# A change to a kernel

A Trainium2 kernel in raw Bass. Each change is traced through the code before it is run; then its result is given, and at the end why.

## The inputs

The reference program's inputs, by name, type and shape:

~~~text
x: float32 [4, 1024, 256]
ctx_1024: float32 [4, 77, 256]
L0_attn_Wq: float32 [256, 256]
L0_attn_Wk: float32 [256, 256]
L0_attn_Wv: float32 [256, 256]
L0_attn_Wb: float32 [256, 4]
L0_attn_conv_q_w: float32 [256, 4]
L0_attn_conv_k_w: float32 [256, 4]
L0_attn_conv_v_w: float32 [256, 4]
L0_attn_local_w: float32 [256, 7]
L0_attn_mid_w: float32 [256, 25]
L0_attn_r_w1: float32 [312, 624]
L0_attn_r_b1: float32 [624]
L0_attn_r_w2: float32 [624, 16]
L0_attn_r_b2: float32 [16]
L0_attn_mix_w: float32 [4, 64]
L0_attn_onorm_w: float32 [64]
L0_attn_Wo: float32 [256, 256]
L0_xattn_wq: float32 [256, 256]
L0_xattn_wk: float32 [256, 256]
L0_xattn_wv: float32 [256, 256]
L0_xattn_wo: float32 [256, 256]
L0_xattn_rel_bias: float32 [32, 16]
L0_ffn_w1: float32 [1024, 256]
L0_ffn_b1: float32 [1024]
L0_ffn_w2: float32 [256, 1024]
L0_ffn_b2: float32 [256]
L1_attn_k: float32 [2048, 256]
L1_attn_v: float32 [2048, 256]
L1_xattn_g_norm: float32 [256]
L1_xattn_null_kv: float32 [2, 64]
L1_xattn_Wq: float32 [256, 1024]
L1_xattn_Wkv: float32 [256, 2048]
L1_xattn_q_scale: float32 [64]
L1_xattn_k_scale: float32 [64]
L1_xattn_Wout: float32 [1024, 256]
L1_xattn_g_out: float32 [256]
L1_ffn_signatures_raw: float32 [64, 256]
L1_ffn_knot_values: float32 [8]
L1_ffn_temperature: float32 [1]
L1_ffn_compress_w1: float32 [256, 64]
L1_ffn_compress_b1: float32 [64]
L1_ffn_compress_w2: float32 [64, 2]
L1_ffn_compress_b2: float32 [2]
L1_ffn_spline_w1: float32 [64, 2, 16]
L1_ffn_spline_b1: float32 [64, 16]
L1_ffn_spline_w2: float32 [64, 16, 1]
L1_ffn_spline_b2: float32 [64, 1]
L1_ffn_directions: float32 [64, 256]
L1_ffn_norm_gamma: float32 [256]
L1_ffn_norm_beta: float32 [256]
L1_ffn_output_scale: float32 [1]
~~~

## The kernel

This version passes the check below. Parts that the changes do not touch are left out, as marked.

~~~python
from contextlib import ExitStack
import numpy as np
import concourse.bass as bass
from concourse import mybir
F32 = mybir.dt.float32
BF16 = mybir.dt.bfloat16
I32 = mybir.dt.int32
ALU = mybir.AluOpType
ACT = mybir.ActivationFunctionType
X = mybir.AxisListType.X
P = 128
NB = 4
D = 256
ND = D // P
L = 1024
NT = L // P
G = NB * P
H = 4
DH = D // H
NOUT = 4
# ... lines 21 to 25 left out
NF = 2 * NOUT + 6
RH = 2 * (D + NF * H)
RM = 125
RC = -(-RH // RM)
# ... lines 30 to 39 left out
FC = FF // P
BANK = 2048
BC = BANK // P
NTL = 64
# ... lines 44 to 54 left out
class Steps:
    def __init__(self, eng, own, counts):
        self.eng, self.own, self.counts, self.past = eng, own, counts, []
    def __call__(self, ins, signal=None, lag=0):
# ... lines 59 to 63 left out
        if len(self.past) > lag:
            self.eng.wait_ge(*self.past[-1 - lag])
# ... lines 66 to 81 left out
def decoder(nc, A, out, upto):
    ctx = ExitStack()
    with ctx:
        def sb(name, shape, dt=F32, c=ctx):
            return c.enter_context(nc.sbuf_tensor(name, shape, dt))
        def sem(name):
            return ctx.enter_context(nc.semaphore(name))
        PS = ctx.enter_context(nc.psum_tensor("PS", [P, 8, 512], F32))
        biasrow = nc.dram_tensor("biasrow", (XH, BROW), F32).ap()
        counts = {}
        ident = sb("ident", [P, P])
# ... lines 93 to 103 left out
        rw1 = sb("rw1", [P, ND, RH])
        rw1f = sb("rw1f", [NF * H, RH])
# ... lines 106 to 141 left out
        S = sb("S", [P, NB, 2, P])
        xa = sb("xa", [P, NB, D])
        xb = sb("xb", [P, NB, D])
        xT = sb("xT", [P, ND, G])
# ... lines 146 to 150 left out
        pool_step, act_step, dve_step = sem("pool_step"), sem("act_step"), sem("dve_step")
        set_pool, set_act, set_dve = sem("set_pool"), sem("set_act"), sem("set_dve")
        loaded, init_done = sem("loaded"), sem("init_done")
        loop_sems = [pool_step, act_step, dve_step]
        def lsem(name):
            s = sem(name)
            loop_sems.append(s)
            return s
        def chunks(a):
            return a.rearrange("(c p) n -> p c n", p=P)
        def row(name, n, parts=P):
            return A[name].rearrange("(a n) -> a n", a=1).broadcast_to([parts, n])
        load_list = [
            (ident[:, :], A["c_ident"]), (maskU[:, :], A["c_maskU"]), (maskI[:, :], A["c_maskI"]),
            (mask1[:, :], A["c_mask1"]), (pairs[:, :, :], A["c_pairs"]), (twohead[:, :], A["c_twohead"]),
            (firsts[:, :], A["c_firsts"]),
            (wbeta[:, :, :], chunks(A["L0_attn_Wb"])),
            (convw[:, 0:2, :], chunks(A["L0_attn_conv_q_w"])), (convw[:, 2:4, :], chunks(A["L0_attn_conv_k_w"])),
            (convw[:, 4:6, :], chunks(A["L0_attn_conv_v_w"])),
            (localw[:, :, :], chunks(A["L0_attn_local_w"])), (midw[:, :, :], chunks(A["L0_attn_mid_w"])),
            (rw1[:, :, :], chunks(A["L0_attn_r_w1"][0:D, :])), (rw1f[:, :], A["L0_attn_r_w1"][D:, :]),
            (rw2[0:RM, 0:RC - 1, :], A["L0_attn_r_w2"][0:RM * (RC - 1), :].rearrange("(c p) n -> p c n", p=RM)),
            (rw2[0:RH - RM * (RC - 1), RC - 1, :], A["L0_attn_r_w2"][RM * (RC - 1):RH, :]),
            (rb1[0:RM, 0:RC - 1], A["L0_attn_r_b1"][0:RM * (RC - 1)].rearrange("(c p) -> p c", p=RM)),
            (rb1[0:RH - RM * (RC - 1), RC - 1:RC], A["L0_attn_r_b1"][RM * (RC - 1):RH].rearrange("(p a) -> p a", a=1)),
            (rb2[:, :], row("L0_attn_r_b2", H * NOUT)),
            (mixw[:, :], A["L0_attn_mix_w"].rearrange("(a h) d -> a (h d)", a=1).broadcast_to([P, D])),
            (wo0[:, :, :], chunks(A["L0_attn_Wo"])),
            (xwq[:, :, :], chunks(A["L0_xattn_wq"])), (xwo[:, :, :], chunks(A["L0_xattn_wo"])),
            (fb1[:, :], row("L0_ffn_b1", FF)), (fb2[:, :], row("L0_ffn_b2", D)),
            (ywq[:, :, :], chunks(A["L1_xattn_Wq"])), (ywo[:, :, :], chunks(A["L1_xattn_Wout"])),
            (ygo[:, :], row("L1_xattn_g_out", D)),
            (cw1[:, :, :], chunks(A["L1_ffn_compress_w1"])),
# ... lines 184 to 189 left out
            (table[:, 3 * GR:4 * GR], A["L1_ffn_spline_w2"].rearrange("t g a -> t (g a)")),
            (table[:, 4 * GR:4 * GR + 1], A["L1_ffn_spline_b2"]),
            (table[:, 4 * GR + 1:4 * GR + 1 + D], A["L1_ffn_directions"]),
            (gam[:, :], row("L1_ffn_norm_gamma", D)), (bet[:, :], row("L1_ffn_norm_beta", D)),
        ]
# ... lines 195 to 200 stand in the diff
                return sb(name, shape, dt, s1)
            ctok = tb("ctok", [MEM, NB, D])
            cT = tb("cT", [P, ND, NB * MEM])
            xwkv = tb("xwkv", [P, ND, 2 * D])
            headmask = tb("headmask", [P, 2])
# ... lines 206 to 214 left out
            tmp_loads = [
                (ctok[:, :, :], A["ctx_rev"].rearrange("b m d -> m b d")),
                (xwkv[:, :, 0:D], chunks(A["L0_xattn_wk"])), (xwkv[:, :, D:2 * D], chunks(A["L0_xattn_wv"])),
                (headmask[:, :], A["c_headmask"]), (ywkv[:, :, :], chunks(A["L1_xattn_Wkv"])),
# ... lines 219 to 226 left out
            c_t, c_tc, k_p, k_c, v_p, v_c = (sem(n) for n in (
                "ctx_T", "ctx_T_copied", "keys_made", "keys_copied", "ktok_made", "ktok_copied"))
            y_t, yk_c, y_c, b_p, b_c, b_out = (sem(n) for n in (
                "yk_T", "yk_stored", "yk_T_copied", "bias_made", "bias_copied", "bias_stored"))
            with nc.Block() as block:
                @block.sync
                def _(sp):
# ... lines 234 to 242 stand in the diff
                    for b in range(NB):
                        for c in range(ND):
                            m = pe.transpose(PS[:, c, b * MEM:(b + 1) * MEM], ctok[:, b, c * P:(c + 1) * P], ident[0:MEM, 0:MEM])
                    m.then_inc(c_t, 1)
                    pe.wait_ge(c_tc, 1)
# ... lines 248 to 264 left out
                    for b in range(NB):
# ... lines 266 to 268 left out
                        for c in range(YC):
                            m = pe.transpose(PS[:, 2 + c // 4, (c % 4) * P:(c % 4) * P + MN], ktok[:, b, c * P:(c + 1) * P], ident[0:MN, 0:MN])
# ... lines 271 to 276 left out
                def _(act):
                    for n, (dst, src) in enumerate(all_loads):
                        if n % 2:
                            act.dma_start(dst, src, allow_slow_non_contiguous=True).then_inc(loaded, 16)
                    do = Steps(act, set_act, counts)
                    act.wait_ge(b_p, 1)
                    for n in range(3):
                        w = min(512, BROW - n * 512)
                        do(act.activation(browsb[:, n * 512:n * 512 + w], PS[0:XH, 4 + n, 0:w], ACT.Copy), b_c)
                @block.vector
                def _(dve):
# ... lines 288 to 291 left out
                    do(dve.tensor_copy(identb[:, :], ident[:, :]))
# ... lines 293 to 306 left out
                    for b in range(NB):
# ... lines 308 to 312 left out
                        do(dve.tensor_reduce(kss[:, 0, b * XH:(b + 1) * XH], ksq[:, :].rearrange("p (h d) -> p h d", h=XH), X, ALU.add))
                    do(dve.tensor_scalar(kss[:, 0, :], kss[:, 0, :], 1e-24, None, ALU.max))
                    rsqrt(dve, do, kss[:, 1, :], kss[:, 0, :], kss[:, 2, :], kss[:, 3, :])
                    for b in range(NB):
                        do(dve.tensor_tensor(ktok[:, b, :].rearrange("p (h d) -> p h d", h=XH),
                                             ktok[:, b, :].rearrange("p (h d) -> p h d", h=XH),
                                             bc(kss[:, 1, b * XH:(b + 1) * XH], YD), ALU.mult), y_c)
                    for b in range(NB):
# ... lines 321 to 328 stand in the diff
                return sb(name, shape, dt, s2)
            w1f = tb("w1f", [P, ND * FF])
            w2f = tb("w2f", [P, FC * D])
            bkt = tb("bkt", [P, BC, D])
            sraw = tb("sraw", [P, ND, NTL])
            sq_ = tb("sq_", [P, ND, NTL])
            sq2 = tb("sq2", [P, ND, NTL])
            cacc = tb("cacc", [P, ND, NCL])
# ... lines 337 to 352 stand in the diff
                    for o in range(ND):
                        for n in range(BC):
                            m = pe.matmul(PS[:, o, 0:D], bkt[:, n, o * P:(o + 1) * P], bkt[:, n, :], start=n == 0, stop=n == BC - 1)
                    m.then_inc(gr_p, 1)
                    pe.wait_ge(ws_p, 1)
                    pe.matmul(PS[:, 2, 0:2], ones[:, :], wsum[:, :], start=True, stop=True).then_inc(ws_r, 1)
                @block.vector
                def _(dve):
                    do = Steps(dve, set_dve, counts)
                    do(dve.memset(ones[:, :], 1.0))
                    dve.wait_ge(loaded2, 16 * len(loads2))
                    do(dve.tensor_reduce(wsum[:, 0:1], w1f[:, :], X, ALU.add, apply_absolute_value=True))
                    do(dve.tensor_reduce(wsum[:, 1:2], w2f[:, :], X, ALU.add, apply_absolute_value=True), ws_p)
                    dve.wait_ge(ws_r, 1)
# ... lines 367 to 373 left out
                    dve.wait_ge(gr_p, 1)
                    do(dve.tensor_copy(gram[:, :, :], PS[:, 0:ND, 0:D]))
                    do(dve.tensor_scalar(sq_[:, :, :], sraw[:, :, :], 0.3, None, ALU.is_gt))
                    do(dve.tensor_scalar(sq2[:, :, :], sraw[:, :, :], -0.3, None, ALU.is_lt))
                    do(dve.tensor_tensor(sq_[:, :, :], sq_[:, :, :], sq2[:, :, :], ALU.subtract))
                    do(dve.tensor_tensor(sq_[:, :, :], sq_[:, :, :], sraw[:, :, :], ALU.subtract))
                    do(dve.tensor_tensor(sigT[:, :, NCL:NS], sraw[:, :, :], sq_[:, :, :], ALU.add))
# ... lines 381 to 387 left out
        def norm_stats(dve, do, src, stats=True):
            if stats:
                for b in range(NB):
                    do(dve.bn_stats(bst[:, b, :], src[:, b, :]), lag=3 if b < NB - 1 else 0)
            for b in range(NB):
                do(dve.bn_aggr(mv[:, b, :], bst[:, b, :]), lag=3 if b < NB - 1 else 0)
            do(dve.tensor_scalar(stat[:, 0, 0:NB], mv[:, :, 1], EPS, None, ALU.add))
            rsqrt(dve, do, rstd[:, :], stat[:, 0, 0:NB], stat[:, 1, 0:NB], stat[:, 2, 0:NB])
        def norm_apply(dve, do, dst, src, gain, shift):
            for b in range(NB):
                do(dve.scalar_tensor_tensor(dst[:, b, :], src[:, b, :], mv[:, b, 0:1], gain[:, :], ALU.subtract, ALU.mult), lag=3)
            for b in range(NB):
                do(dve.scalar_tensor_tensor(dst[:, b, :], dst[:, b, :], rstd[:, b:b + 1], shift[:, b, :], ALU.mult, ALU.add), lag=0 if b == NB - 1 else 3)
        def layer_norm(dve, do, dst, src, signal=None, stats=True):
            norm_stats(dve, do, src, stats)
            for b in range(NB):
                do(dve.tensor_scalar(dst[:, b, :], src[:, b, :], mv[:, b, 0:1], rstd[:, b:b + 1], ALU.subtract, ALU.mult), signal,
                   lag=3 if b < NB - 1 else 0)
        def table_for(act, do, func):
            do(act.activation(spare[:, :], ident[:, 0:1], func))
        class Turn:
# ... lines 409 to 411 left out
            def pe(self, pe):
                for c in range(ND):
                    for b in range(NB):
                        m = pe.transpose(PS[:, self.bank + c, b * P:(b + 1) * P], self.src[:, b, c * P:(c + 1) * P], ident[:, :])
                    m.then_inc(self.made, 1)
            def act(self, act, do):
                act.wait_ge(self.made, 1)
                do(act.activation(self.dst[:, 0, :], PS[:, self.bank, :], ACT.Copy), self.ready)
            def dve(self, dve, do):
# ... lines 421 to 430 stand in the diff
                cross_attention0(t)
            if upto >= 3:
                ternary_ffn()
            if upto >= 4:
                bank_attention()
# ... lines 436 to 439 left out
        def delta_attention(t):
            st = ExitStack()
            with st:
# ... lines 443 to 447 left out
                O4 = tb("O4", [P, NB, NOUT, D])
                sA = ExitStack()
                with sA:
# ... lines 451 to 454 left out
                    turn = Turn("x_group", xa, xT, 6)
                    with nc.Block() as block:
                        @block.tensor
                        def _(pe):
                            turn.pe(pe)
                            pe.wait_ge(turn.ready, 2)
                            for b in range(NB):
                                for c in range(ND):
                                    m = pe.matmul(PS[:, 6, b * H:(b + 1) * H], xT[:, c, b * P:(b + 1) * P], wbeta[:, c, :], start=c == 0, stop=c == ND - 1)
                            m.then_inc(proj_b, 1)
                            for o in range(3 * ND):
                                for c in range(ND):
                                    m = pe.matmul(PS[:, o, :], wqkv[:, c, o * P:(o + 1) * P], xT[:, c, :], start=c == 0, stop=c == ND - 1)
                                m.then_inc(proj, 1)
                        @block.scalar
                        def _(act):
# ... lines 471 to 483 left out
                            for o in range(3 * ND):
                                act.wait_ge(proj, o + 1)
                                do(act.activation(raw[:, o, :, KQ - 1:KQ - 1 + P], PS[:, o, :].rearrange("p (b l) -> p b l", b=NB), ACT.Copy), copied)
# ... lines 487 to 491 left out
                        def _(dve):
                            do = Steps(dve, dve_step, counts)
                            do(dve.tensor_copy(raw[:, :, :, 0:KQ - 1], hist[:, :, :, :]))
                            turn.dve(dve, do)
                            dve.wait_ge(tanh_b, 1)
                            do(dve.tensor_scalar(beta[:, :, :], beta[:, :, :], 0.5, 0.5, ALU.mult, ALU.add))
                            do(dve.tensor_scalar(nbeta[:, :, :], beta[:, :, :], -1.0, None, ALU.mult), lag=1)
                            for o in range(3 * ND):
                                dve.wait_ge(copied, o + 1)
                                a = acc[:, o, :].rearrange("p (b l) -> p b l", b=NB)
                                do(dve.tensor_scalar(a, raw[:, o, :, 0:P], convw[:, o, 0:1], None, ALU.mult))
                                for k in range(1, KQ):
                                    do(dve.scalar_tensor_tensor(a, raw[:, o, :, k:k + P], convw[:, o, k:k + 1], a, ALU.mult, ALU.add),
                                       convd if k == KQ - 1 else None)
                                do(dve.tensor_copy(hist[:, o, :, :], raw[:, o, :, P:P + KQ - 1]))
# ... lines 507 to 533 left out
                        def _(act):
                            do = Steps(act, act_step, counts)
                            for b in range(NB):
                                act.wait_ge(tt, b + 1)
                                bn = 2 * (b % 2)
                                do(act.activation(sq[:, b, :], PS[:, bn, :], ACT.Square), sqd)
                                do(act.activation(xb[:, b, :], PS[:, bn, 0:D], ACT.Copy))
                                do(act.activation(kt[:, b, :], PS[:, bn, D:2 * D], ACT.Copy))
                                do(act.activation(O4[:, b, 3, :], PS[:, bn + 1, 0:D], ACT.Copy), tcp)
                            for b in range(NB):
                                act.wait_ge(bk_p, b + 1)
                                do(act.activation(kq[:, b, :, :].rearrange("p a n -> p (a n)"), PS[:, 4 + b, :], ACT.Copy))
                        @block.vector
                        def _(dve):
                            do = Steps(dve, dve_step, counts)
                            for b in range(NB):
                                dve.wait_ge(sqd, b + 1)
                                do(dve.tensor_reduce(ss[:, 0, b * 8:b * 8 + 8], sq[:, b, :].rearrange("p (h d) -> p h d", d=DH), X, ALU.add))
                            do(dve.tensor_scalar(ss[:, 0, :], ss[:, 0, :], 1e-12, None, ALU.add))
                            rsqrt(dve, do, ss[:, 1, :], ss[:, 0, :], ss[:, 2, :], ss[:, 3, :])
                            dve.wait_ge(tcp, NB)
                            for b in range(NB):
                                for w, m in enumerate((xb, kt)):
                                    v = m[:, b, :].rearrange("p (h d) -> p h d", d=DH)
                                    do(dve.tensor_tensor(v, v, bc(ss[:, 1, b * 8 + w * H:b * 8 + w * H + H], DH), ALU.mult), nrm if w else None)
# ... lines 559 to 623 left out
                        def _(act):
                            do = Steps(act, act_step, counts)
                            def product(k):
                                for c in range(ND):
                                    if k > 1:
                                        act.wait_ge(taps_p, ND * (k - 2) + c + 1)
                                    dst = (prod if k else early)[:, c, :].rearrange("p (b l) -> p b l", b=NB)
                                    do(act.activation(dst, vh[:, c, :, HV - (KM - 1) + k:HV - (KM - 1) + k + P], ACT.Copy, scale=midw[:, c, k:k + 1]), prod_r, lag=1)
                            for n in range(len(LEVELS) + 1):
                                for b in range(NB):
                                    act.wait_ge(up, n * NB + b + 1)
                                    do(act.activation(U[:, b, :, :].rearrange("p h n -> p (h n)"), PS[:, 2 * b + 1, :], ACT.Copy), uc)
                                    k = (n * NB + b) // 2
                                    if b % 2 and k < PT:
                                        product(k)
                        @block.gpsimd
                        def _(pool):
                            do = Steps(pool, pool_step, counts)
                            for b in range(NB):
                                pool.wait_ge(m1, b + 1)
                                do(pool.tensor_tensor(T[b], T[b], bc(nbeta[:, b, :], P), ALU.mult))
                                do(pool.tensor_tensor(T[b], T[b], rows(ident[:, :], H), ALU.add), t0)
                            for k in range(PT):
                                for c in range(ND):
                                    pool.wait_ge(prod_r, ND * k + c + 1)
                                    if k:
                                        do(pool.tensor_tensor(early[:, c, :], early[:, c, :], prod[:, c, :], ALU.add), taps_p, lag=1)
# ... lines 651 to 682 left out
                with sD:
                    R = xb
                    u = O4[:, :, 2, :]
# ... lines 686 to 688 left out
                    with nc.Block() as block:
                        @block.tensor
                        def _(pe):
                            for b in range(NB):
                                for h in range(H):
                                    r = slice((h % 2) * DH, (h % 2 + 1) * DH)
# ... lines 695 to 701 left out
                            for b in range(NB):
                                pe.wait_ge(rd, b + 1)
                                for h in range(H):
                                    m = pe.matmul(PS[:, 2 * b, 256 + h * DH:256 + (h + 1) * DH], U[:, b, h, :], R[:, b, h * DH:(h + 1) * DH], start=True, stop=True)
                                m.then_inc(um, 1)
                            for b in range(NB):
                                pe.wait_ge(ucp, b + 1)
                                for pr in range(2):
                                    pe.matmul(PS[:, 2 * b + 1, pr * P:(pr + 1) * P], kq[:, b, pr, P:2 * P], S[:, b, pr, :], start=True, stop=False, skip_group_check=True)
                                    for h in (2 * pr, 2 * pr + 1):
                                        m = pe.matmul(PS[:, 2 * b + 1, h * DH:(h + 1) * DH], aT[:, b, h, :], u[:, b, h * DH:(h + 1) * DH], start=False, stop=h % 2 == 1, skip_group_check=True)
# ... lines 713 to 716 left out
                            for b in range(NB):
                                for w in range(2):
                                    for c in range(ND):
                                        m = pe.transpose(PS[:, 2 * b, (w * ND + c) * P:(w * ND + c + 1) * P], branch[:, w, c, b * P:(b + 1) * P], ident[:, :])
                                m.then_inc(bt, 1)
                        @block.scalar
                        def _(act):
                            do = Steps(act, act_step, counts)
                            for b in range(NB):
                                act.wait_ge(um, b + 1)
                                do(act.activation(u[:, b, :], PS[:, 2 * b, 256:512], ACT.Copy), ucp)
                            for b in range(NB):
                                act.wait_ge(sp_, b + 1)
                                do(act.activation(O4[:, b, 2, :], PS[:, 2 * b + 1, 0:256], ACT.Copy), ocp)
                            for b in range(NB):
                                act.wait_ge(bt, b + 1)
                                do(act.activation(O4[:, b, 0:2, :].rearrange("p w n -> p (w n)"), PS[:, 2 * b, :], ACT.Copy))
                        @block.vector
                        def _(dve):
# ... lines 736 to 741 left out
                            for b in range(NB):
                                dve.wait_ge(ks, b + 1)
                                do(dve.tensor_tensor(R[:, b, :], O4[:, b, 3, :], PS[:, 2 * b, 0:D], ALU.subtract))
                                v = R[:, b, :].rearrange("p (h d) -> p h d", h=H)
                                do(dve.tensor_tensor(v, v, bc(beta[:, b, :], DH), ALU.mult), rd)
                            for b in range(NB):
                                dve.wait_ge(ocp, b + 1)
                                for k in range(2):
                                    r = slice(k * DH, (k + 1) * DH)
                                    dS = PS[r, 2 * b + 1, 256:512].rearrange("p (a n) -> p a n", a=2)[:, :, k * DH:(k + 1) * DH]
                                    do(dve.tensor_tensor(S[r, b, :, k * DH:(k + 1) * DH], S[r, b, :, k * DH:(k + 1) * DH], dS, ALU.add))
                sQ.close()
# ... lines 754 to 760 stand in the diff
                    F = sb("F", [P, NB, NF, H], F32, sE)
                    sd, cd, sr, fr, ft = (lsem(n) for n in ("squares", "crosses", "sums_taken", "features", "features_turned"))
                    with nc.Block() as block:
                        @block.scalar
# ... lines 765 to 776 stand in the diff
                            for b in range(NB):
                                if b >= 2:
                                    pool.wait_ge(sr, b - 1)
                                o = 0
                                for i in range(3):
                                    n = 3 - i
                                    do(pool.tensor_tensor(crs[:, b % 2, o:o + n, :], rows(O4[:, b, i, :], n), O4[:, b, i + 1:NOUT, :], ALU.mult),
                                       cd if i == 2 else None)
                                    o += n
                        @block.vector
                        def _(dve):
# ... lines 788 to 795 stand in the diff
                            var = F[:, :, 1:2 * NOUT:2, :]
                            smv = sm[:, :, :].rearrange("p b (i h) -> p b i h", i=NOUT)
                            s2v = s2_[:, :, :].rearrange("p b (i h) -> p b i h", i=NOUT)
# ... lines 799 to 812 stand in the diff
                with sF:
                    h1 = sb("h1", [RM, RC, G], F32, sF)
                    lg = sb("lg", [P, NB * H, NOUT], F32, sF)
                    lm = sb("lm", [P, NB * H], F32, sF)
                    wO = sb("wO", [P, NOUT, D], F32, sF)
                    msq = sb("msq", [P, 2, NB, D], F32, sF)
                    mw = sb("mw", [P, NB, D], F32, sF)
                    ms = sb("ms", [P, 5, NB * H], F32, sF)
                    mw_r, mww_r, mn = lsem("mix_times_w1"), lsem("mix_times_w1w2"), lsem("mix_normed")
                    r1, r1c, r2, lr, ex, mx, m2, mt, mtc, wop = (lsem(n) for n in (
                        "router_h", "router_h_silu", "logits", "logits_less_max", "logits_exp", "mixed", "mix_squared", "mix_turned", "mix_turned_copied", "attn_out"))
                    with nc.Block() as block:
                        @block.tensor
# ... lines 826 to 835 stand in the diff
                                    if not b:
                                        pe.wait_ge(r1c, m_ + 1)
                                    m = pe.matmul(PS[:, 5, b * 16:(b + 1) * 16], h1[0:w, m_, b * P:(b + 1) * P], rw2[0:w, m_, :], start=m_ == 0, stop=m_ == RC - 1)
                            m.then_inc(r2, 1)
                            for b in range(NB):
                                pe.wait_ge(mn, b + 1)
                                for c in range(ND):
                                    m = pe.transpose(PS[:, b, c * P:(c + 1) * P], mix[:, b, c * P:(c + 1) * P], ident[:, :])
# ... lines 844 to 850 left out
                        def _(act):
                            do = Steps(act, act_step, counts)
                            for m_ in range(RC):
                                w = min(RM, RH - m_ * RM)
                                act.wait_ge(r1, m_ + 1)
                                do(act.activation(h1[0:w, m_, :], PS[0:w, m_, :], ACT.Silu, bias=rb1[0:w, m_:m_ + 1]), r1c)
# ... lines 857 to 859 left out
                            for b in range(NB):
                                act.wait_ge(mx, b + 1)
                                do(act.activation(msq[:, 0, b, :], mix[:, b, :], ACT.Square), m2)
                                act.wait_ge(mw_r, b + 1)
                                do(act.activation(msq[:, 1, b, :], mw[:, b, :], ACT.Square), m2)
                            for b in range(NB):
                                act.wait_ge(mt, b + 1)
                                do(act.activation(qkT[:, 0:ND, b * P:(b + 1) * P], PS[:, b, 0:D].rearrange("p (c i) -> p c i", c=ND), ACT.Copy), mtc)
                        @block.gpsimd
                        def _(pool):
                            do = Steps(pool, pool_step, counts)
                            for b in range(NB):
                                pool.wait_ge(mx, b + 1)
                                do(pool.tensor_tensor(mw[:, b, :], mix[:, b, :], mixw[:, :], ALU.mult), mw_r)
                            for b in range(NB):
                                pool.wait_ge(m2, 2 * b + 2)
                                do(pool.tensor_tensor(mix[:, b, :], mw[:, b, :], onormw[:, :], ALU.mult), mww_r)
                        @block.vector
                        def _(dve):
# ... lines 879 to 882 left out
                            do(dve.tensor_reduce(lm[:, :], lg[:, :, :], X, ALU.max))
                            do(dve.tensor_tensor(lg[:, :, :], lg[:, :, :], bc(lm[:, :], NOUT), ALU.subtract), lr)
                            dve.wait_ge(ex, 1)
                            do(dve.tensor_reduce(lm[:, :], lg[:, :, :], X, ALU.add))
                            do(dve.reciprocal(lm[:, :], lm[:, :]))
                            do(dve.tensor_tensor(lg[:, :, :], lg[:, :, :], bc(lm[:, :], NOUT), ALU.mult))
                            do(dve.tensor_scalar(lg[:, :, :], lg[:, :, :], 1.0 - 4.0 * 0.01, 0.01, ALU.mult, ALU.add))
                            for b in range(NB):
                                p = lg[:, b * H:(b + 1) * H, :].rearrange("p h i -> p i h")
                                do(dve.tensor_tensor(wO[:, :, :].rearrange("p i (h d) -> p i h d", h=H), O4[:, b, :, :].rearrange("p i (h d) -> p i h d", h=H), bc(p, DH), ALU.mult))
                                do(dve.tensor_reduce(mix[:, b, :], wO[:, :, :].rearrange("p i n -> p n i"), X, ALU.add), mx)
                            for b in range(NB):
                                for k in range(2):
                                    dve.wait_ge(m2, 2 * b + k + 1)
                                    do(dve.tensor_reduce(ms[:, k, b * H:(b + 1) * H], msq[:, k, b, :].rearrange("p (h d) -> p h d", h=H), X, ALU.add),
                                       lag=0 if k and b == NB - 1 else 1)
                            do(dve.tensor_scalar(ms[:, 0, :], ms[:, 0, :], 1.0 / DH, EPS, ALU.mult, ALU.add))
# ... lines 900 to 902 left out
                            do(dve.tensor_scalar(ms[:, 1, :], ms[:, 1, :], 1.0 / DH, EPS, ALU.mult, ALU.add))
                            rsqrt(dve, do, ms[:, 0, :], ms[:, 1, :], ms[:, 3, :], ms[:, 4, :])
                            do(dve.tensor_tensor(ms[:, 0, :], ms[:, 0, :], ms[:, 2, :], ALU.mult))
                            for b in range(NB):
                                dve.wait_ge(mww_r, b + 1)
                                v = mix[:, b, :].rearrange("p (h d) -> p h d", h=H)
                                do(dve.tensor_tensor(v, v, bc(ms[:, 0, b * H:(b + 1) * H], DH), ALU.mult), mn, lag=3)
                            for b in range(NB):
                                dve.wait_ge(wop, b + 1)
                                do(dve.tensor_tensor(xb[:, b, :], xa[:, b, :], PS[:, 4 + b, 0:D], ALU.add))
                                do(dve.bn_stats(bst[:, b, :], xb[:, b, :]), lag=0 if b == NB - 1 else 1)
                            layer_norm(dve, do, xa, xb, stats=False)
        def cross_attention0(t):
            st = ExitStack()
            with st:
# ... lines 918 to 921 left out
                def load(sp):
                    for h in range(XH):
                        slot = (h % 8) // 2 * 4 + h // 8 * 2 + h % 2
                        src = biasrow[h:h + 1, bass.ds(t * P, P)]
                        sp.dma_start(bias[:, slot, :], bass.AP(src.tensor, src.offset, [[1, P], [1, MEM]])).then_inc(b_in, 16)
# ... lines 927 to 963 left out
                    def _(sp):
                        before[0](sp)
# ... lines 966 to 1088 left out
        def ternary_ffn():
            st = ExitStack()
            with st:
                PB = PS[:, :, :].bitcast(BF16)
# ... lines 1093 to 1119 left out
                def quant(dve, do, todo, signal):
                    lag = len(todo) - 1
# ... lines 1122 to 1127 left out
                with nc.Block() as block:
                    @block.gpsimd
                    def _(pool):
                        do = Steps(pool, pool_step, counts)
                        do(pool.tensor_tensor(xaf[:, :, :], xa[:, :, :], rows(fb2[:, :], NB), ALU.add), xaf_r)
                    @block.tensor
                    def _(pe):
                        pe.wait_ge(q_r, NB)
                        for c in range(ND):
                            for b in range(NB):
                                m_ = pe.transpose(PB[:, c, b * P:(b + 1) * P], q1[:, b, c * P:(c + 1) * P], identb[:, :])
                        m_.then_inc(q_t, 1)
                        pe.wait_ge(q_tc, 1)
                        for b in range(NB):
                            if b >= 2:
                                pe.wait_ge(h_r, 2 * (b - 1))
                            for n in range(2):
                                for c in range(ND):
                                    m_ = pe.matmul(PS[:, 2 + 2 * (b % 2) + n, :], q1T[:, c, b * P:(b + 1) * P], f1[:, c, n * 512:(n + 1) * 512], start=c == 0, stop=c == ND - 1)
                                m_.then_inc(h_p, 1)
                        for b in range(NB):
                            pe.wait_ge(q2r, b + 1)
                            for c in range(FC):
                                m_ = pe.transpose(PB[:, b % 2, c * P:(c + 1) * P], q2[:, b % 2, c * P:(c + 1) * P], identb[:, :])
                            m_.then_inc(q2t, 1)
# ... lines 1153 to 1155 left out
                            for c in range(FC):
                                m_ = pe.matmul(PS[:, 6 + b % 2, 0:D], q2T[:, b % 2, c, :], f2[:, c, :], start=c == 0, stop=c == FC - 1)
                            m_.then_inc(y_p, 1)
# ... lines 1159 to 1211 left out
        def bank_attention():
            st = ExitStack()
            with st:
# ... lines 1215 to 1220 left out
                with nc.Block() as block:
# ... lines 1222 to 1248 left out
                    def _(act):
                        do = Steps(act, act_step, counts)
                        turn_x.act(act, do)
                        turn_xs.act(act, do)
                        for n in range(BC):
                            act.wait_ge(s_p, n + 1)
                            if n >= 3:
                                act.wait_ge(o_p, n - 2)
                            do(act.activation(gl[:, n % 3, :], PS[:, n % 3, :], ACT.Gelu), s_g)
                    @block.vector
                    def _(dve):
# ... lines 1260 to 1266 left out
                        for b in range(NB):
                            do(dve.tensor_scalar(xs[:, b, :], xa[:, b, :], n2[:, 1, b:b + 1], float(np.sqrt(np.float32(BANK))), ALU.mult, ALU.mult), x_r,
                               lag=0 if b == NB - 1 else 3)
                        turn_xs.dve(dve, do)
                        dve.wait_ge(o_p, BC)
# ... lines 1272 to 1331 left out
                    def _(pool):
                        do = Steps(pool, pool_step, counts)
                        do(pool.memset(k2[:, :, :, :, :], 0.0))
                        for b in range(NB):
                            if b >= 2:
                                pool.wait_ge(sp_, 2 * b - 2)
                            for k in range(2):
                                r = slice(k * YD, (k + 1) * YD)
                                do(pool.tensor_copy(k2[r, b % 2, :, k, :], yk[r, :, b, :]), k2_r)
# ... lines 1341 to 1436 left out
        def spline_ffn(t):
            st = ExitStack()
            with st:
# ... lines 1440 to 1461 left out
                with nc.Block() as block:
                    @block.sync
                    def _(sp):
                        sp.wait_ge(xab_r, 1)
                        sp.wait_ge(x_used, 1)
                        load_x(sp, t + 1)
                        for b in range(NB):
                            sp.wait_ge(x_done, b + 1)
                            sp.dma_start(out[b, bass.ds(t * P, P), :], xb[:, b, :]).then_inc(x_out, 16)
                    @block.gpsimd
                    def _(pool):
                        do = Steps(pool, pool_step, counts)
                        do(pool.tensor_tensor(xab[:, :, :], xa[:, :, :], rows(bet[:, :], NB), ALU.add), xab_r)
# ... lines 1475 to 1498 left out
                    def _(act):
                        do = Steps(act, act_step, counts)
                        turn.act(act, do)
                        act.wait_ge(s_p, 1)
                        do(act.activation(e[:, :, :].rearrange("p b n -> p (b n)"), PS[:, 2, 0:NB * NS], ACT.Exp, scale=ntemp[:, 0:1]), s_e)
                        act.wait_ge(h_p, 1)
                        do(act.activation(hT[:, :], PS[0:CH, 3, :], ACT.Gelu, bias=cb1[:, :]), h_c)
                        act.wait_ge(c_r, 1)
                        do(act.activation(cp[:, :, :], cp[:, :, :], ACT.Tanh), c_t)
                        act.wait_ge(o_t, 1)
                        do(act.activation(ohT[:, :], PS[0:NTL, 1, :], ACT.Copy), o_c)
                    @block.vector
                    def _(dve):
# ... lines 1512 to 1523 left out
                        for dst, kn, _ in pair:
                            do(ts(dst[:, :, :], ix[:, :, :], 0.0, kn[:, 0:1], ALU.is_equal, ALU.mult), lag=1)
                        for j in range(1, NK - 1):
                            for _, kn, tmp in pair:
                                do(ts(tmp[:, :, :], ix[:, :, :], float(j), kn[:, j:j + 1], ALU.is_equal, ALU.mult), lag=1)
                            for dst, _, tmp in pair:
                                do(tt(dst[:, :, :], dst[:, :, :], tmp[:, :, :], ALU.add), lag=1 if j < NK - 2 else 0)
# ... lines 1531 to 1533 left out
                        def first_max(dst, g):
                            do(dve.tensor_reduce(cm[:, :], g, X, ALU.max))
                            do(tt(dst, g, bc(cm[:, :], NCL), ALU.is_equal))
                            do(tt(dst, dst, fi, ALU.mult))
                            do(dve.tensor_reduce(cm[:, :], dst, X, ALU.max))
# ... lines 1539 to 1542 left out
                        for b in range(NB):
                            tl = e[:, b, NCL:NS].rearrange("p (k j) -> p k j", j=TPC)
                            do(tt(oh2[:, b, NCL:NS].rearrange("p (k j) -> p k j", j=TPC), tl, bc(c8[:, b, :], TPC), ALU.mult), lag=0 if b == NB - 1 else 3)
                        for b in range(NB):
                            do(dve.tensor_reduce(sg[:, b, :], oh2[:, b, NCL:NS].rearrange("p (k j) -> p j k", j=TPC), X, ALU.add), lag=0 if b == NB - 1 else 3)
                        first_max(l8[:, :, :], sg[:, :, :])
                        for b in range(NB):
                            do(tt(oh[:, b, NCL:NS].rearrange("p (k j) -> p k j", j=TPC), bc(c8[:, b, :], TPC), rows(l8[:, b, :], NCL), ALU.mult),
                               o_r if b == NB - 1 else None, lag=0 if b == NB - 1 else 3)
# ... lines 1552 to 1555 left out
                        for b in range(NB):
                            do(stt(hh[:, b, :], tr[:, b, 0:GR], cp[:, b, 0:1], tr[:, b, 2 * GR:3 * GR], ALU.mult, ALU.add), lag=3)
                        for b in range(NB):
                            do(stt(hh[:, b, :], tr[:, b, GR:2 * GR], cp[:, b, 1:2], hh[:, b, :], ALU.mult, ALU.add), lag=3)
                        for b in range(NB):
                            do(stt(hh[:, b, :], hh[:, b, :], 0.0, tr[:, b, 3 * GR:4 * GR], ALU.max, ALU.mult), lag=0 if b == NB - 1 else 3)
                        do(dve.tensor_reduce(mg[:, :], hh[:, :, :], X, ALU.add))
                        do(tt(mg[:, :], mg[:, :], tr[:, :, 4 * GR], ALU.add))
                        do(ts(mg[:, :], mg[:, :], oscale[:, 0:1], None, ALU.mult))
                        for b in range(NB):
                            do(stt(xb[:, b, :], tr[:, b, 4 * GR + 1:TAB], mg[:, b:b + 1], xa[:, b, :], ALU.mult, ALU.add), x_used if b == NB - 1 else None,
                               lag=0 if b == NB - 1 else 3)
                        norm_stats(dve, do, xb)
# ... lines 1569 to 1580 stand in the diff
                @block.sync
                def _(sp):
                    for s in (x_in, x_out):
                        sp.wait_ge(s, 16 * NB)
                        sp.sem_clear(s)
                @block.gpsimd
                def _(pool):
                    for s in loop_sems[0::4]:
                        pool.sem_clear(s)
                @block.scalar
                def _(act):
                    for s in loop_sems[1::4]:
                        act.sem_clear(s)
                @block.vector
                def _(dve):
                    for s in loop_sems[2::4]:
                        dve.sem_clear(s)
                @block.tensor
                def _(pe):
                    for s in loop_sems[3::4]:
                        pe.sem_clear(s)
# ... lines 1602 to 1621 left out
_INS = ['x', 'L0_attn_Wq', 'L0_attn_Wk', 'L0_attn_Wv', 'L0_attn_Wb', 'L0_attn_conv_q_w', 'L0_attn_conv_k_w',
        'L0_attn_conv_v_w', 'L0_attn_local_w', 'L0_attn_mid_w', 'L0_attn_r_w1', 'L0_attn_r_b1', 'L0_attn_r_w2',
        'L0_attn_r_b2', 'L0_attn_mix_w', 'L0_attn_onorm_w', 'L0_attn_Wo', 'L0_xattn_wq', 'L0_xattn_wk',
        'L0_xattn_wv', 'L0_xattn_wo', 'L0_xattn_rel_bias', 'L0_ffn_b1', 'L0_ffn_b2', 'L1_attn_k', 'L1_attn_v',
# ... lines 1626 to 1630 left out
def layout(inputs):
# ... lines 1632 to 1635 left out
    arrays["L1_attn_kT"] = np.asarray(inputs["L1_attn_k"]).T
    arrays["L1_ffn_sigT"] = np.asarray(inputs["L1_ffn_signatures_raw"]).T
# ... lines 1638 to 1641 left out
    A = {n: nc.dram_tensor("in_" + n, a.shape, mybir.dt.from_np(a.dtype), kind="ExternalInput").ap() for n, a in arrays.items()}
# ... lines 1643 to 1653 left out
~~~

## The check

Each version is built for the chip and then run in the instruction-level simulator with its race detector on. The run must end, and the outputs must be finite and agree with the reference within bounds. A version can fail by a data race, a semaphore race, a deadlock, NaN or inf, wrong values, a read of memory that it has not written, or a refusal by the build. The simulator fills memory that was never written with NaN and refuses most reads of bytes that still belong to an earlier tile.

## Change 1, to the kernel above

~~~diff
--- before.py
+++ after.py
@@ -195,6 +195,13 @@
         load_list += [(wqkv[:, :, i * D:(i + 1) * D], chunks(A[n])) for i, n in
                       enumerate(("L0_attn_Wq", "L0_attn_Wk", "L0_attn_Wv"))]
         load_list += [(onormw[:, h * DH:(h + 1) * DH], row("L0_attn_onorm_w", DH)) for h in range(H)]
+        x_in, x_out = sem("x_in"), sem("x_out")
+        def load_x(sp, t):
+            for b in range(NB):
+                sp.dma_start(xa[:, b, :], A["x"][b, bass.ds(t * P, P), :]).then_inc(x_in, 16)
+        bk = sb("bk", [P, ND, BANK])
+        bv = sb("bv", [P, BC, D])
+        bank_loaded, loaded2 = sem("bank_loaded"), sem("loaded_b")
         s1 = ExitStack()
         with s1:
             def tb(name, shape, dt=F32):
@@ -234,9 +241,12 @@
                     for n, (dst, src) in enumerate(all_loads):
                         if n % 2 == 0:
                             sp.dma_start(dst, src, allow_slow_non_contiguous=True).then_inc(loaded, 16)
+                    sp.dma_start(bk[:, :, :], chunks(A["L1_attn_kT"])).then_inc(bank_loaded, 16)
+                    sp.dma_start(bv[:, :, :], chunks(A["L1_attn_v"])).then_inc(bank_loaded, 16)
                     sp.wait_ge(b_c, 3)
                     sp.dma_start(biasrow[:, :], browsb[:, :]).then_inc(b_out, 16)
                     sp.wait_ge(b_out, 16)
+                    sp.wait_ge(bank_loaded, 32)
                 @block.tensor
                 def _(pe):
                     pe.wait_ge(loaded, 16 * len(all_loads))
@@ -321,8 +331,6 @@
                         dve.wait_ge(y_t, b + 1)
                         do(dve.tensor_scalar(yk[:, :, b, :], PS[:, 2:4, :].rearrange("p n (c m) -> p (n c) m", m=P)[:, :, 0:MN],
                                              qks[:, 0:1], None, ALU.mult), yk_c)
-        bk = sb("bk", [P, ND, BANK])
-        bv = sb("bv", [P, BC, D])
         s2 = ExitStack()
         with s2:
             def tb(name, shape, dt=F32):
@@ -337,16 +345,18 @@
             ones = tb("ones", [P, P])
             wsum = tb("wsum", [P, 2])
             wsc = tb("wsc", [P, 2])
-            loaded2, ws_p, ws_r, gr_p = sem("loaded_b"), sem("wsum_ready"), sem("wsum_total"), sem("gram_made")
+            ws_p, ws_r, gr_p = sem("wsum_ready"), sem("wsum_total"), sem("gram_made")
             loads2 = [(w1f[:, :].rearrange("p (c n) -> p c n", c=ND), chunks(A["L0_ffn_w1T"])),
                       (w2f[:, :].rearrange("p (c n) -> p c n", c=FC), chunks(A["L0_ffn_w2T"])),
-                      (bkt[:, :, :], chunks(A["L1_attn_k"])),
-                      (bk[:, :, :], chunks(A["L1_attn_kT"])), (bv[:, :, :], chunks(A["L1_attn_v"])), (sraw[:, :, :], chunks(A["L1_ffn_sigT"]))]
+                      (sraw[:, :, :], chunks(A["L1_ffn_sigT"])), (bkt[:, :, :], chunks(A["L1_attn_k"]))]
             with nc.Block() as block:
                 @block.sync
                 def _(sp):
                     for dst, src in loads2:
                         sp.dma_start(dst, src).then_inc(loaded2, 16)
+                    load_x(sp, 0)
+                    sp.wait_ge(x_in, 16 * NB)
+                    sp.sem_clear(x_in)
                 @block.tensor
                 def _(pe):
                     pe.wait_ge(loaded2, 16 * len(loads2))
@@ -421,10 +431,6 @@
                 dve.wait_ge(self.made, 2)
                 dve.wait_ge(self.ready, 1)
                 do(dve.tensor_copy(self.dst[:, 1, :], PS[:, self.bank + 1, :]), self.ready)
-        x_in, x_out = sem("x_in"), sem("x_out")
-        def load_x(sp, t):
-            for b in range(NB):
-                sp.dma_start(xa[:, b, :], A["x"][b, bass.ds(t * P, P), :]).then_inc(x_in, 16)
         def body(t):
             delta_attention(t)
             if upto >= 2:
@@ -754,7 +760,7 @@
                 fT = tb("fT", [NF * H, G])
                 sE = ExitStack()
                 with sE:
-                    sqs = sb("sqs", [P, 2, NOUT * D], F32, sE)
+                    sqs = sb("sqs", [P, NOUT * H, DH], F32, sE)
                     crs = sb("crs", [P, 2, 6, D], F32, sE)
                     sm = sb("sm", [P, NB, NOUT * H], F32, sE)
                     s2_ = sb("s2_", [P, NB, NOUT * H], F32, sE)
@@ -765,12 +771,14 @@
                         def _(act):
                             do = Steps(act, act_step, counts)
                             for b in range(NB):
-                                if b >= 2:
-                                    act.wait_ge(sr, b - 1)
-                                do(act.activation(sqs[:, b % 2, :], O4[:, b, :, :].rearrange("p i d -> p (i d)"), ACT.Square), sd)
+                                for i in range(NOUT):
+                                    for h in range(H):
+                                        do(act.activation(sqs[:, i * H + h, :], O4[:, b, i, h * DH:(h + 1) * DH], ACT.Square,
+                                                          accum_out=s2_[:, b, i * H + h:i * H + h + 1]), lag=NOUT * H - 1)
+                            do(act.activation(sqs[:, 0, 0:1], s2_[:, NB - 1, NOUT * H - 1:], ACT.Copy), sd)
                             table_for(act, do, ACT.Silu)
                             act.wait_ge(ft, 1)
-                            do(act.activation(fT[:, :], PS[0:NF * H, 0, :], ACT.Copy))
+                            do(act.activation(fT[:, :], PS[0:NF * H, 7, :], ACT.Copy))
                         @block.gpsimd
                         def _(pool):
                             do = Steps(pool, pool_step, counts)
@@ -788,8 +796,6 @@
                             do = Steps(dve, dve_step, counts)
                             for b in range(NB):
                                 do(dve.tensor_reduce(sm[:, b, :], O4[:, b, :, :].rearrange("p i (h d) -> p (i h) d", h=H), X, ALU.add))
-                                dve.wait_ge(sd, b + 1)
-                                do(dve.tensor_reduce(s2_[:, b, :], sqs[:, b % 2, :].rearrange("p (h d) -> p h d", d=DH), X, ALU.add))
                                 dve.wait_ge(cd, b + 1)
                                 do(dve.tensor_reduce(F[:, b, 2 * NOUT:NF, :].rearrange("p f h -> p (f h)"), crs[:, b % 2, :, :].rearrange("p f (h d) -> p (f h) d", h=H), X, ALU.add), sr)
                             mean = F[:, :, 0:2 * NOUT:2, :]
@@ -799,14 +805,19 @@
                             do(dve.tensor_scalar(mean, smv, 1.0 / DH, None, ALU.mult))
                             do(dve.tensor_tensor(sm[:, :, :], sm[:, :, :], sm[:, :, :], ALU.mult))
                             do(dve.tensor_scalar(sm[:, :, :], sm[:, :, :], 1.0 / DH, None, ALU.mult))
+                            dve.wait_ge(sd, 1)
                             do(dve.tensor_tensor(s2_[:, :, :], s2_[:, :, :], sm[:, :, :], ALU.subtract))
                             do(dve.tensor_scalar(var, s2v, 1.0 / (DH - 1), None, ALU.mult))
                             do(dve.tensor_scalar(F[:, :, 2 * NOUT:NF, :], F[:, :, 2 * NOUT:NF, :], 1.0 / DH, None, ALU.mult), fr)
                         @block.tensor
                         def _(pe):
+                            for m_ in range(RC):
+                                w = min(RM, RH - m_ * RM)
+                                for c in range(ND):
+                                    pe.matmul(PS[0:w, m_, :], rw1[:, c, m_ * RM:m_ * RM + w], xT[:, c, :], start=c == 0, stop=False)
                             pe.wait_ge(fr, 1)
                             for b in range(NB):
-                                m = pe.transpose(PS[0:NF * H, 0, b * P:(b + 1) * P], F[:, b, :, :].rearrange("p f h -> p (f h)"), ident[:, :])
+                                m = pe.transpose(PS[0:NF * H, 7, b * P:(b + 1) * P], F[:, b, :, :].rearrange("p f h -> p (f h)"), ident[:, :])
                             m.then_inc(ft, 1)
                 mix = tb("mix", [P, NB, D])
                 sF = ExitStack()
@@ -826,10 +837,7 @@
                         def _(pe):
                             for m_ in range(RC):
                                 w = min(RM, RH - m_ * RM)
-                                cols = slice(m_ * RM, m_ * RM + w)
-                                for c in range(ND):
-                                    pe.matmul(PS[0:w, m_, :], rw1[:, c, cols], xT[:, c, :], start=c == 0, stop=False)
-                                pe.matmul(PS[0:w, m_, :], rw1f[:, cols], fT[:, :], start=False, stop=True).then_inc(r1, 1)
+                                pe.matmul(PS[0:w, m_, :], rw1f[:, m_ * RM:m_ * RM + w], fT[:, :], start=False, stop=True).then_inc(r1, 1)
                             for b in range(NB):
                                 for m_ in range(RC):
                                     w = min(RM, RH - m_ * RM)
@@ -1569,12 +1577,6 @@
                         dve.wait_ge(xab_r, 1)
                         norm_apply(dve, do, xb, xb, gam, xab)
                         layer_norm(dve, do, xb, xb, x_done)
-        with nc.Block() as block:
-            @block.sync
-            def _(sp):
-                load_x(sp, 0)
-                sp.wait_ge(x_in, 16 * NB)
-                sp.sem_clear(x_in)
         with nc.Fori(0, NT) as t:
             body(t)
             with nc.Block() as block:
~~~

### Trace

1. The hunks, in order.
 - `x_in`, `x_out`, `load_x`, `bk`, `bv` and `loaded2` move above the `s1` stack; `bank_loaded` is new.
 - The first setup block's sync queue gains two DMAs, into `bk` and `bv`, and a wait on `bank_loaded` for 32.
 - The old `bk` and `bv` lines go.
 - `loads2` shrinks from six entries to four; `load_x(sp, 0)`, its wait and its clear join the second setup block.
 - The old definitions of `x_in`, `x_out` and `load_x` go.
 - `sqs` becomes [128, 16, 64].
 - The features block's ScalarE makes 64 Square activations with `accum_out` into `s2_`, then one Copy that signals `sd`. `fT` is copied from bank 7.
 - DVE drops its per-b square reduction and waits for `sd` once.
 - PE issues the `rw1` half of the router matmuls into banks `m_` in the features block; the feature transposes go to bank 7.
 - The router block keeps only the `rw1f` matmuls.
 - The separate block that loaded x goes.

2. Bank loads. `bk` takes 2·2048·4 = 16 KiB per partition and `bv` 16·256·4 = 16 KiB. They are now live during `s1` as well as `s2`. The sizes of the `s1` tiles are mostly left out, so that peak cannot be formed; the `s2` peak does not grow. Two DMAs share `bank_loaded`. Can the wait pass early? 32 is the full sum of 16 + 16, and the Trainium skill's DMA page warns only about intermediate values. `sp.wait_ge(bank_loaded, 32)` covers both, and their readers come in later blocks.

3. `loads2`. Four DMAs increment `loaded2` to 64, and both waits are written `16 * len(loads2)` = 64. `sraw`, `bkt`, `w1f` and `w2f` are all still in the list. The counts close.

4. First x load. `load_x(sp, 0)` makes four DMAs into `xa`, bringing `x_in` to 64. The sync queue waits for `16 * NB` = 64 and then clears. No printed line lets another engine wait on `x_in` here, and the next increments come from `load_x(sp, t + 1)` on the same queue. At the end of an iteration `x_in` is again 64 and is cleared. Printed setup lines do not touch `xa`. The body's first reader, `turn.pe`, is in a later block, as it was before. This closes on the 64 against 64 and on the clear following its wait.

5. Router matmuls moved. NF = 2·4 + 6 = 14, NF·H = 56, RH = 2·(256 + 56) = 624, RC = 5. For m_ = 0, w = 125, columns 0 to 124, bank 0; for m_ = 2, columns 250 to 374, bank 2; for m_ = 4, w = 124, columns 500 to 623, bank 4. Each bank gets c = 0 with start and c = 1 without, and stays open until the `rw1f` matmul with `start=False, stop=True`. Could something clear those written bits meanwhile? The four transposes write `PS[0:NF * H, 7, ...]`, bank 7. A starting matmul clears only its own bank, by the PSUM page of the Trainium skill. Nothing else in the features block touches banks 0 to 4, and the router block's bank 5 group comes later. The sums survive.

6. Is `xT` valid at that earlier point? It is written by the first block's `turn` and was read by the router block after this one, so it is intact in between. `rw1` is loaded in setup. The `fT` copy reads bank 7 after `ft`, raised by the last transpose. `rw1f` and `fT` are read in the next block. Closed.

7. The ScalarE loop. The instruction is emitted first, then `do` runs, and `self.eng.wait_ge(*self.past[-1 - lag])` puts a wait behind it. Lag 0 waits on the instruction just emitted; lag 15 waits on the one 15 before it. The append is among left-out lines, but the existing lag 3 loops fit only this reading: the fifth `scalar_tensor_tensor` in `norm_apply` reads what the first one wrote.
 Number the activations 0 to 63. After 14 there is no wait (15 entries). After 15 the wait is for 0; then 16 rewrites `sqs[:, 0, :]`, last written by 0. Middle: after 31 the wait is for 16, and 32 rewrites that slot. Last: after 63 the wait is for 48. The rewriting of `sqs` is covered exactly.

8. The closing Copy. `act.activation(sqs[:, 0, 0:1], s2_[:, NB - 1, NOUT * H - 1:], ACT.Copy)` writes slot 0, whose last writer is 48 (b = 3, i = 0, h = 0). That was waited for, so this write closes. It reads `s2_[:, 3, 15]`. Who wrote that? Activation 63 (b = 3, i = 3, h = 3), through `accum_out=s2_[:, b, i * H + h:i * H + h + 1]`. Is 63 waited for before the Copy? The last wait emitted is for 48; activations 49 to 63 may be in flight. No other wait stands between 63 and the Copy.

9. Does the ScalarE queue order make that read safe? The queue is FIFO, but issue order alone does not make the result visible. The VectorE page of the Trainium skill records precisely this: with no semaphore between, a ScalarE accumulator output used as the next operation's `scale` operand is read stale. Here it is the input of the next operation, the same read-after-write one instruction apart. The Copy's own `do` waits on `sd`, but only after the Copy has been issued, so it does not help. Elsewhere in the printed lines lagged loops whose results are read next end with `lag=0` on the last trip, for example `lag=3 if b < NB - 1 else 0` in `norm_stats`; this loop uses 15 on every trip.

10. Value effect. The Copy's result in `sqs[:, 0, 0:1]` is used by nobody, so a stale value would not by itself reach an output. The access is nonetheless an unordered write and read of the same four bytes per partition, which the race detector examines without regard to use.

11. DVE on `s2_`. It waits `sd` at 1, raised by the Copy, before the subtraction. Elements of 49 to 62 rely on earlier ScalarE instructions completing before the Copy does. The passing `x_used` signal, on the last of four lagged operations, leans on the same engine completion order. The DVE overwrite of `s2_` follows the Copy's read through `sd`.

12. Remaining waits. Pool still waits on `sr` at `b - 1` for reuse of `crs[:, b % 2]`, and DVE still raises `sr` after each `cd`. No removed increment has a waiter left: ScalarE's old `sr` wait went too, and `sd` is raised once and awaited at 1. No cycle appears. `sqs` shrinks from 8 KiB to 4 KiB, so the features block's space falls.

13. Weighing. The moved loads, the bank 7 change and the split accumulation close. The one fault on every schedule is the missing wait between activation 63 and the Copy that reads its accumulator cell, in the first pass through the body. The forecast is a data race on `s2_[:, 3, 15]` between two ScalarE instructions. The residual doubt is whether the detector orders neighbouring ScalarE instructions by itself, and the unseen `s1` space sum.

Verdict before the run: it fails with a data race (chance of passing: 20 in 100).

### Result

The version failed with a data race.

~~~text
RaceCondition: Single-core race (core 0)
READ(s2_) without proper synchronization with prior op WRITE(s2_) which is Activation instruction #199, but this READ is only synchronized with Activation instructions through #184.
Prior Instruction I-2109 : ACT Activation wait:S[act_step]>=72 out=[dt.float32@sqs_set+960:[[1024, 128], [1, 64]], dt.float32@s2__set+63:[[64, 128], [1, 1]]] in=[dt.float32@O4_set+4032:[[4096, 128], [1, 64]], 0, 1, 0] func=ActivationFunctionType.Square  update:S[act_step]++1
Current Instruction I-2111 : ACT Activation wait:S[act_step]>=73 out=[dt.float32@sqs_set:[[1024, 128], [1, 1]]] in=[dt.float32@s2__set+63:[[64, 128], [1, 1]], 0, 1, 0] func=ActivationFunctionType.Copy  update:S[squares]++1
~~~

## Why change 1 failed

Another version passed the same check. Against the failing version:

~~~diff
--- before.py
+++ after.py
@@ -774,7 +774,8 @@
                                 for i in range(NOUT):
                                     for h in range(H):
                                         do(act.activation(sqs[:, i * H + h, :], O4[:, b, i, h * DH:(h + 1) * DH], ACT.Square,
-                                                          accum_out=s2_[:, b, i * H + h:i * H + h + 1]), lag=NOUT * H - 1)
+                                                          accum_out=s2_[:, b, i * H + h:i * H + h + 1]),
+                                           lag=0 if b == NB - 1 and i * H + h == NOUT * H - 1 else NOUT * H - 1)
                             do(act.activation(sqs[:, 0, 0:1], s2_[:, NB - 1, NOUT * H - 1:], ACT.Copy), sd)
                             table_for(act, do, ACT.Silu)
                             act.wait_ge(ft, 1)
~~~

The closing `act.activation(sqs[:, 0, 0:1], s2_[:, NB - 1, NOUT * H - 1:], ACT.Copy)` reads the cell that the last Square activation writes through `accum_out`. That Square is the 64th, number 63 from 0. Every Square is issued with `lag=NOUT * H - 1`, which is 15, so the wait after number 63 is for number 48, and the Copy starts with 49 to 63 unawaited.

The message agrees. I-2109 writes `s2__set+63` and is Activation #199. I-2111 reads that cell but is synchronized only through #184, and 199 − 184 = 15. Its `S[act_step]>=73` is one above I-2109's own `>=72`, which fits a wait that trails by a fixed distance.

The repair gives the last Square `lag=0`, so its own completion is awaited before the Copy reads. That orders the named pair and so cures it. It also puts all 64 accumulations before the Copy that signals `sd`.

The deciding rule is that same-engine issue order does not order a read after a write. The message enforces it, and the VectorE page reports a ScalarE accumulator output read stale by the next operation. On a chip the Copy's own value is unused. Harm would need DVE to read `s2_` after `sd` before the cell had landed (not run).

The trace in hindsight. The forecast was right. Steps 7 and 8 decided it: the wait after number 63 is for 48, while the Copy reads what 63 wrote. The message's #199 and #184 show the same distance of 15.

One remark is too wide. Step 9 says that lagged loops whose results are read next end with `lag=0`, but the first loop of `norm_apply` keeps `lag=3` on its last trip, because each later reader stands four operations behind its writer. The conclusion of step 9 stands, since the Copy stands directly behind its writer.

Step 7 read the order of append and wait from left-out lines, inferred from the lagged loops; the message bears it out. Step 11's reliance on ScalarE completion order was not tested by this run; in the passing version the wait on 63 makes it unnecessary.

Both doubts of step 13 are settled: the detector does not order neighbouring ScalarE instructions by itself, and the version was built and reached simulation, so the unseen space sum fits. The trace named no second fault.

To carry over. When a run of operations is given a lag and the instruction directly behind it on the same engine reads the last result, check that the final trip waits with lag 0, even when the reader exists only to raise a signal.
